# A change to a kernel

A Trainium2 kernel in raw Bass for eight cores. Each change is traced through the code before it is run; then its result is given, and at the end why.

## The inputs

From the reference program:

~~~python
kernel_name = 'mk_vit_tower_d1_tok_img1024_r4_29ede4'
~~~

The reference program's inputs, by name, type and shape, before any split over the cores:

~~~text
x: float32 [32, 3, 256, 256]
L0_tok_scharr: float32 [2, 1, 3, 3]
L0_attn_Wq: float32 [256, 1024]
L0_attn_Wk: float32 [256, 1024]
L0_attn_Wv: float32 [256, 1024]
L0_attn_W_pre_th: float32 [16, 16]
L0_attn_W_post_th: float32 [16, 16]
L0_attn_mem_k: float32 [16, 4, 64]
L0_attn_mem_v: float32 [16, 4, 64]
L0_attn_head_scale_params: float32 [1, 16, 1, 1]
L0_attn_Wg: float32 [256, 1024]
L0_attn_bg: float32 [1024]
L0_attn_Wo: float32 [1024, 256]
L0_ffn_w1: float32 [256, 1024]
L0_ffn_b1: float32 [1024]
L0_ffn_w2: float32 [1024, 256]
L0_ffn_b2: float32 [256]
~~~

## The kernel

This version passes the check below. Parts that the changes do not touch are left out, as marked.

~~~python
from contextlib import ExitStack
import concourse.bass as bass
from concourse import mybir
F32 = mybir.dt.float32
ALU = mybir.AluOpType
ACT = mybir.ActivationFunctionType
AXIS = mybir.AxisListType
P = 128
GRAY = (0.2989, 0.587, 0.114)
LN_EPS = 1e-5
NORM_EPS = 1e-12
QK_SCALE = 10.0
# ... lines 13 to 85 left out
               ("first_moments", 1), ("first_q", 0, 0), ("first_q", 0, 1), ("first_norm", 1), ("first_k", 0, 0),
               ("first_sum_q", 0), ("first_k", 0, 1), ("mem_k", 0), ("first_turn_q", 0), ("first_xn_t", 1),
               ("first_sum_k", 0), ("first_q", 1, 0), ("first_turn_k", 0), ("dots0", 0, 8), ("first_k_rows", 0),
               ("first_q", 1, 1))
class Tally:
    def __init__(self, eng):
        self.eng, self.seen = eng, {}
    def __call__(self, sem, events=1):
        self.seen[sem.name] = (sem, self.seen.get(sem.name, (sem, 0))[1] + events)
# ... lines 95 to 105 stand in the diff
    HD = H * DH
    KT = D // P
    TT = N // P
    FT = HD // P
    WF = w1.shape[1] // P
    J = MEM + N
    R = P // H
    NB = N // R
    NP = NB // 2
# ... lines 115 to 120 left out
    ORDER = [p for n in range(NP // 2) for p in (NP - 1 - n, n)]
    LAST_ORDER = ORDER[:5] + [6, 4, 7, 2, 5, 3, 9, 11, 8, 10, 12]
    assert NP == 16 and sorted(LAST_ORDER) == sorted(ORDER)
    FIRST_ORDER = [2, 6, 4, 3, 0, 5, 1, 15, 13, 14, 11, 12, 9, 10, 8, 7]
    assert sorted(FIRST_ORDER) == sorted(ORDER) and FIRST_ORDER[-1] == ORDER[-1] and LAST_ORDER[:AHEAD + 2] == ORDER[:AHEAD + 2]
    def later(s, n, order):
        return ((s + n) % NP, order if s + n < NP else ORDER)
    def before(s, order):
        return (s - 1, order) if s else (NP - 1, ORDER)
    def new_tile(s, order):
        return all((p < NP // 2) != (order[s] < NP // 2) for p in order[:s])
# ... lines 132 to 134 left out
    def negated(p):
        return any(plan(2 * p + k)[0] == "low" for k in range(2))
    def plan(b):
        n = cols(b)
        if n <= TOPK:
            return "all", 0, 0
        drop = n - TOPK
        low = drop // 8 + 1
        return ("low", low, drop % 8) if low < 8 else ("top", TOPK // 8, 7)
    with ExitStack() as ctx:
        def sb(name, shape):
            return ctx.enter_context(nc.sbuf_tensor(name, shape, F32))
        def sem(name):
            return ctx.enter_context(nc.semaphore(name))
# ... lines 149 to 158 left out
        post_mix = sb("post_mix", [P, P])
# ... lines 160 to 178 left out
        wide = sb("wide", [P, FT, N])
# ... lines 180 to 185 left out
        mix_n = sb("mix_n", [P, 2, 2, P])
# ... lines 187 to 196 left out
        top8 = sb("top8", [P, 2, 2, 8])
        cut8 = sb("cut8", [P, 2, 2, 8])
        neg_max = sb("neg_max", [P, 2, 2])
        total = sb("total", [P, 2, 2])
        inv_total = sb("inv_total", [P, 2, 2])
# ... lines 202 to 237 left out
        pool_step = sem("pool_step")
        act_step = sem("act_step")
        dve_step = sem("dve_step")
        block_step = [sem(f"block_step{k}") for k in range(2)]
        max_step = [sem(f"max_step{k}") for k in range(2)]
        sum_step = sem("sum_step")
        pe_act = [sem(f"bank{i}_full_for_act") for i in range(4)]
        pe_dve = [sem(f"bank{i}_full_for_dve") for i in range(4)]
        bank_free = [sem(f"bank{i}_free") for i in range(4)]
        first_x_here = [sem(f"first_x_here{t}") for t in range(2)]
        first_gray = sem("first_gray")
        x_here = sem("x_here")
# ... lines 250 to 255 stand in the diff
        mv_ready = sem("mv_ready")
        rstd_ready = sem("rstd_ready")
        rstd_tile = sem("rstd_tile")
        xn_tile = sem("xn_tile")
        xn_ready = sem("xn_ready")
        sum_rows_ready = sem("sum_rows_ready")
        sums_ready = sem("sums_ready")
        k_root_ready = sem("k_root_ready")
        q_root_ready = sem("q_root_ready")
# ... lines 265 to 270 left out
        h_kept = sem("h_kept")
# ... lines 272 to 284 left out
        max_ready = sem("max_ready")
        exp_ready = sem("exp_ready")
        inv_ready = sem("inv_ready")
        mix_ready = sem("mix_ready")
        pt_full = [sem(f"pt_full{k}") for k in range(2)]
# ... lines 290 to 304 left out
                return [f"{step}.{part[0]}.{part[1]}"]
            return [f"{'first_' if whose == 'first' else ''}{step}.{n}" for n in range(*part)] if step in CHUNKS else []
        def rotate(steps, among=(0, 1, 2, 3)):
            names = [u for step in steps for u in units(*step)]
            return {u: among[n % len(among)] for n, u in enumerate(names)}
        def slots(schedule):
            return [step for s in range(NP) for step in schedule[s]]
        FILL = [("first", *step) for step in FIRST_STEPS]
        TAIL = [("own", step, 1) for step in OWN_STEPS]
# ... lines 314 to 320 stand in the diff
            def batch(first, last, i):
                order, schedule = (FIRST_ORDER, FIRST_SCHEDULE) if first else (LAST_ORDER, LAST_SCHEDULE) if last else (ORDER, SCHEDULE)
                BANK.update(rotate(slots(schedule)))
# ... lines 324 to 337 stand in the diff
                after()
            steps(TAIL, B - 1)
        def hurried(step, t):
            return step == "first_norm" or step == "own_norm" and t == TT - 1
        def load_halo(eng, image):
            for dx in range(3):
                lo, hi = max(0, 1 - dx), min(D, D + 1 - dx)
                eng.dma_start(halo[dx:dx + 3 * C - 2:3, :, lo:hi], image[:, P - 1:P + 1, lo + dx - 1:hi + dx - 1]
                              ).then_inc(halo_here, 16)
        @block.sync
        def _(sp):
            tally = Tally(sp)
            def prologue():
                for r in range(2):
                    sp.sem_inc(by_row_free[r], 1)
                with nc.allow_non_contiguous_dma(reason="weights of a few hundred words, once"):
                    sp.dma_start(dots1[:, 3, 0:18],
                                   scharr.rearrange("a b c d -> (a b c d)").partition_broadcast(P)).then_inc(loaded_filters, 16)
                    sp.wait_ge(zeroed, tally(zeroed))
                    load_halo(sp, x[0])
                    for k in range(2):
                        for t, dy, col in ((0, 2, P - 1), (1, 0, 0)):
                            row = scharr[k, 0, dy:dy + 1, :]
                            taps = bass.AP(row.tensor, row.offset, [[0, C], [1, 3], [1, 1]])
                            sp.dma_start(halo_w[:, k, t, col:col + 1], taps).then_inc(loaded_halo_w, 16)
                    for n, w in enumerate((W_pre, W_post)):
                        sp.dma_start(mix_in[:, n, :], w).then_inc(loaded_pool, 16)
                    for e in range(2):
                        sp.dma_start(dots1[0:H * MEM, 5 + e, 0:DH],
                                       mem_k.rearrange("h m d -> (h m) d")).then_inc(loaded_pool, 16)
                    for n, b in enumerate((bg, b1)):
                        sp.dma_start(bias_in[FT * n:FT * n + FT], b.rearrange("(f p) -> f p", p=P)).then_inc(loaded_pool, 16)
                    sp.dma_start(head_scale_all, head_scale.rearrange("a h b c -> (a b c h)").partition_broadcast(P)
                                   ).then_inc(loaded_pool, 16)
                    sp.dma_start(b2_sb[:], b2.partition_broadcast(P)).then_inc(loaded_pool, 16)
                    sp.wait_ge(first_gray, tally(first_gray))
                sp.dma_start(wv_sb[:], Wv.rearrange("(k p) n -> p k n", p=P)).then_inc(loaded_pe, 16)
                sp.dma_start(wo_sb[:], Wo.rearrange("(f p) n -> p f n", p=P)).then_inc(loaded_wo, 16)
                for dst, src in ((wg_sb, Wg), (w1_sb, w1)):
                    sp.dma_start(dst[:], src.rearrange("(k p) n -> p k n", p=P)).then_inc(loaded_pe, 16)
                sp.dma_start(w2_sb[:], w2.rearrange("(k p) n -> p k n", p=P)).then_inc(loaded_pe, 16)
            def regroup(s, order):
                r = s % 2
                p = order[s]
                if new_tile(s, order):
                    sp.wait_ge(dots_ready, tally(dots_ready))
                sp.wait_ge(by_row_free[r], tally(by_row_free[r]))
                n = cols(2 * p + 1)
                for k in range(2):
# ... lines 387 to 389 left out
                    sp.dma_start(by_row[:, r, k, 0:n], src[i0:i0 + R, :, 0:n]).then_inc(by_row_here[r], 16)
            def background(step, i, lo=0, hi=1):
                if step == "load_x":
                    sp.wait_ge(halo_free, tally(halo_free))
                    load_halo(sp, x[i + 1])
                if step == "own_down":
                    sp.wait_ge(out_ready, tally(out_ready))
                    sp.dma_start(out[i, P * lo:P * lo + P], h_new[:, lo]).then_inc(out_stored, 16)
                if step == "add_output":
                    sp.wait_ge(out_ready, tally(out_ready))
                    sp.dma_start(out[i - 1].rearrange("(t p) d -> p t d", p=P), out_sb[:]).then_inc(out_stored, 16)
            def core(s, order, first, last):
                if s is None:
                    for n in range(AHEAD + 2):
# ... lines 404 to 410 stand in the diff
            def chain(ins):
                ins.then_inc(pool_step, 1)
                pool.wait_ge(pool_step, tally(pool_step))
            def make_gray():
                pool.wait_ge(x_here, tally(x_here, 16))
                inner = gray[:, :, 1:D + 1]
                chain(pool.tensor_scalar(inner, x_in[:, 0], GRAY[0], 1.0, ALU.mult, ALU.mult))
                for c in (1, 2):
                    chain(pool.tensor_scalar(x_in[:, c], x_in[:, c], GRAY[c], 1.0, ALU.mult, ALU.mult))
# ... lines 420 to 422 left out
            def prologue():
# ... lines 424 to 441 left out
                chain(pool.tensor_scalar(halo_w, halo_w, dots1[32:32 + 3 * C, 8, 0:1], 1.0, ALU.mult, ALU.mult))
# ... lines 443 to 453 left out
            def constants():
                pool.wait_ge(loaded_pool, tally(loaded_pool, 16 * (2 + 2 + 2 + 1 + 1)))
                pool.sem_inc(const_dve, 1)
                for n, mix in enumerate((pre_mix, post_mix)):
# ... lines 458 to 465 left out
                chain(pool.tensor_scalar(pre_mix[:], pre_mix[:], QK_SCALE, 1.0, ALU.mult, ALU.mult))
                pool.wait_ge(mv_ready, tally(mv_ready))
                mem = slice(0, H * MEM)
                chain(pool.tensor_scalar(total[mem, 0, 0:1], total[mem, 0, 0:1], NORM_EPS * NORM_EPS, 1.0, ALU.max, ALU.mult))
                chain(pool.tensor_tensor(total[mem, 0, 1:2], total[mem, 0, 0:1], power[mem, 0:1], ALU.pow))
                for e in range(2):
                    chain(pool.tensor_scalar(dots0[mem, 0, DH * e:DH * e + DH], dots1[mem, 5 + e, 0:DH], total[mem, 0, 1:2], 1.0,
                                             ALU.mult, ALU.mult))
                pool.sem_inc(const_pe, 1)
                pool.sem_inc(const_act, 1)
            def normalise_prepare(w, t0=0, t1=TT):
                pool.wait_ge(mv_ready, tally(mv_ready, t1 - t0))
                rs, sh = rstd[:, w, t0:t1], shift[:, w, t0:t1]
                chain(pool.tensor_scalar(rs, mv[:, w, t0:t1, 1], LN_EPS, 1.0, ALU.add, ALU.mult))
                chain(pool.tensor_tensor(rs, rs, power[:].to_broadcast([P, t1 - t0]), ALU.pow))
                chain(pool.tensor_tensor(sh, mv[:, w, t0:t1, 0], rs, ALU.mult))
                chain(pool.tensor_scalar(sh, sh, -1.0, 1.0, ALU.mult, ALU.mult))
                pool.sem_inc(rstd_ready, 1)
            def inverse_root(norms):
                chain(pool.tensor_scalar(norms, norms, NORM_EPS * NORM_EPS, 1.0, ALU.max, ALU.mult))
                chain(pool.tensor_tensor(norms, norms, power[:].to_broadcast([P, H]), ALU.pow))
            def spread_root(t):
                inverse_root(root_k[:, t])
                chain(pool.tensor_scalar(k_spread[:, t].rearrange("p (r h) -> p r h", h=H),
                                         root_k[:, t].unsqueeze(1).to_broadcast([P, R, H]), 1.0, 1.0, ALU.mult, ALU.mult))
            def mask_future(s, order):
                pool.wait_ge(scores_copied, tally(scores_copied))
                for k in range(2):
# ... lines 494 to 504 stand in the diff
                if s == 0 or order is FIRST_ORDER and new_tile(s, order):
                    pool.wait_ge(k_rows_ready, tally(k_rows_ready))
                pool.wait_ge(by_row_here[r], tally(by_row_here[r], 32))
                keys = by_row[:, r, :, MEM:n]
                ins = pool.tensor_tensor(keys, keys, k_rows[:, 0:n - MEM].unsqueeze(1).to_broadcast([P, 2, n - MEM]), ALU.mult)
                if s < NP - 1:
                    ins.then_inc(by_row_scaled[r], 1)
                    return
                chain(ins)
                pool.sem_inc(by_row_scaled[r], 1)
                pool.sem_inc(k_rows_free, 1)
            def core(s, order, first, last):
                if s is None:
                    scale_rows(0, order)
                    for n in range(AHEAD):
                        scale_rows(n + 1, order)
                        mask_future(n, order)
                    return
                if s + AHEAD < NP or not last:
# ... lines 524 to 530 stand in the diff
                    rs = rstd[:, 0, lo:lo + 1]
                    chain(pool.tensor_scalar(rs, mv[:, 0, lo, 1:2], LN_EPS, 1.0, ALU.add, ALU.mult))
                    chain(pool.tensor_tensor(rs, rs, power[:], ALU.pow))
                    pool.sem_inc(rstd_tile, 1)
                if step == "own_norm" and lo == 0:
                    normalise_prepare(0, lo, lo + 1)
                if step == "first_turn_q":
                    pool.wait_ge(sums_ready, tally(sums_ready))
                    inverse_root(root_q[:, lo])
# ... lines 540 to 544 left out
                if step == "scale_wo":
                    pool.wait_ge(loaded_wo, tally(loaded_wo, 16))
                    for f in range(FT):
                        chain(pool.tensor_scalar(wo_sb[:, f, :], wo_sb[:, f, :], head_scale_in[:, f:f + 1], 0.5, ALU.mult, ALU.mult))
# ... lines 549 to 558 left out
                if step == "keep_h":
                    chain(pool.tensor_copy(h_cur[:], h_new[:]))
                    pool.sem_inc(h_kept, 1)
# ... lines 562 to 568 left out
                if step == "edges" and hi == 2:
                    pool.wait_ge(abs_ready, tally(abs_ready))
# ... lines 571 to 574 left out
                if step == "root_k":
                    if lo == 0:
                        pool.wait_ge(sums_ready, tally(sums_ready))
                    for t in range(lo, hi):
                        spread_root(t)
                    if hi == TT:
                        pool.sem_inc(k_root_ready, 1)
                if step == "root_q":
                    if lo == 1:
# ... lines 584 to 590 stand in the diff
            holder = {}
            def take_bank(u):
                holder[BANK[u]] = u
                pe.wait_ge(bank_free[BANK[u]], tally(bank_free[BANK[u]]))
                return bank(u)
            def copied(u):
                if holder[BANK[u]] == u:
                    pe.wait_ge(bank_free[BANK[u]], tally.peek(bank_free[BANK[u]]))
            def prologue():
# ... lines 600 to 613 left out
            def score_products(s, order):
# ... lines 615 to 618 left out
                for at, ks, n in score_parts(p):
                    mm = pe.matmul(score_ps[r][:, at:at + len(ks) * n], pre_mix[:], by_row[:, r, ks[0]:ks[-1] + 1, 0:n],
                                   start=True, stop=True)
                mm.then_inc(score_full[r], 1)
            def post_products(s, order):
                for k in range(2):
                    b = 2 * order[s] + k
                    n = cols(b)
                    pe.wait_ge(mix_ready, tally(mix_ready))
                    pe.wait_ge(pt_free[k], tally(pt_free[k]))
                    tiles = [(j, min(j + P, n)) for j in range(0, n, P)]
                    for t, (j0, j1) in enumerate(tiles):
                        last_mm = pe.matmul(pt_ps[k][0:j1 - j0, P * t:P * t + P], probs[:, s % 2, k, j0:j1], mix_n[:, s % 2, k, :],
                                            start=True, stop=True)
                    last_mm.then_inc(pt_full[k], 1)
            def core(s, order, first, last):
# ... lines 635 to 638 left out
                if not (s == 0 and first):
                    post_products(*before(s, order))
                if s + AHEAD < NP or not last:
                    score_products(*later(s, AHEAD, order))
            def values(lo, hi):
# ... lines 644 to 647 left out
                for g in range(lo, hi):
                    u = f"values.{g}"
                    ps = take_bank(u)
                    for f in (2 * g, 2 * g + 1):
                        for n, (vals, pt, i0) in enumerate(((v_sb[:, 0], pt0, 0), (v_sb[:, 1], pt1, I1), (v_rest, pt_rest, N - R))):
# ... lines 653 to 696 left out
            def dots(name, t, heads, n):
                ps = take_bank(name)
                for at, h in enumerate(heads):
                    rows = slice(DH * (h % 2), DH * (h % 2) + DH)
                    mm = pe.matmul(ps[:, n * at:n * at + n], q_t[rows, h // 2, P * t:P * t + P], k_t[rows, h // 2, 0:n],
                                   start=True, stop=True)
                mm.then_inc(pe_act[BANK[name]], 1)
            def own_values(t):
# ... lines 705 to 711 left out
                for n in range(2):
                    u = f"own_values.{n}"
                    ps = take_bank(u)
                    for f in range(FT // 2 * n, FT // 2 * (n + 1)):
                        for at, (vals, pt, i0, i1, o0) in enumerate(parts):
                            for e in range(2):
                                h = 2 * f + e
                                o = P * (f % (FT // 2)) + o0
                                mm = pe.matmul(ps[DH * e:DH * e + DH, o:o + i1 - i0], vals[:, DH * h:DH * h + DH], pt[:, h, i0:i1],
                                               start=(at == 0), stop=(at == len(parts) - 1))
# ... lines 722 to 729 left out
            def background(step, i, lo=0, hi=1):
# ... lines 731 to 742 left out
                if step == "own_up":
                    copied("own_xn_t")
                    for n, full_sem in enumerate((pe_act, pe_dve)):
                        u = f"own_up.{n}"
                        ps = take_bank(u)
                        for at in range(WF // 2):
                            f = WF // 2 * n + at
                            for c in range(KT):
                                mm = pe.matmul(ps[:, P * at:P * at + P], w1_sb[:, c, P * f:P * f + P], xn_t[:, c, P * lo:P * lo + P],
# ... lines 752 to 843 left out
                if step in ("first_q", "first_k"):
# ... lines 845 to 850 left out
                    for at in range(FT // 2):
                        f = FT // 2 * hi + at
                        for c in range(KT):
                            mm = pe.matmul(ps[:, P * at:P * at + P], (wq_sb if step == "first_q" else wk_sb)[:, c, P * f:P * f + P],
# ... lines 855 to 865 left out
                    pe.transpose(take_bank(u)[:, 0:P], k_spread[:, lo, :], ident[:]).then_inc(pe_act[BANK[u]], 1)
                if step == "k_rows":
                    pe.wait_ge(k_root_ready, tally(k_root_ready))
                    ps = take_bank(step)
                    for t in range(TT):
                        mm = pe.transpose(ps[:, P * t:P * t + P], k_spread[:, t, :], ident[:])
                    mm.then_inc(pe_act[BANK[step]], 1)
                if step == "dots0":
                    for u in range(lo, hi):
# ... lines 875 to 881 stand in the diff
            at = {}
            def full(u):
                act.wait_ge(pe_act[BANK[u]], tally(pe_act[BANK[u]]))
                return bank(u)
            def both(ins, u, ready):
                ins.then_inc(act_step, 1)
                act.wait_ge(act_step, tally(act_step))
                act.sem_inc(bank_free[BANK[u]], 1)
                act.sem_inc(ready, 1)
            def free(ins, u):
                ins.then_inc(bank_free[BANK[u]], 1)
            def halves(ps):
                return ps[:].rearrange("p (e n) -> p e n", e=2)
            def prologue():
# ... lines 896 to 903 left out
            def constants():
                act.wait_ge(const_act, tally(const_act))
                ps = full("mem_k.0")
                act.mul(half_bg[:], ps[:, H * MEM:H * MEM + FT], 0.5)
# ... lines 908 to 912 left out
                free(ins, "mem_k.0")
            def copy_scores(s, order):
                act.wait_ge(scores_free, tally(scores_free))
                r = s % 2
                act.wait_ge(score_full[r], tally(score_full[r]))
                for at, ks, n in score_parts(order[s]):
                    ins = act.mul(scores[:, s % 4, ks[0]:ks[-1] + 1, 0:n],
                                  score_ps[r][:, at:at + len(ks) * n].rearrange("p (k n) -> p k n", n=n),
                                  -1.0 if negated(order[s]) else 1.0)
                ins.then_inc(act_step, 1)
                act.wait_ge(act_step, tally(act_step))
                act.sem_inc(score_free[r], 1)
# ... lines 925 to 931 stand in the diff
                    kind = plan(b)[0]
# ... lines 933 to 938 stand in the diff
                    n = cols(b)
                    act.wait_ge(pt_full[k], tally(pt_full[k]))
                    for t, j0 in enumerate(range(0, n, P)):
                        m = min(P, n - j0)
                        src = pt_ps[k][0:m, P * t:P * t + P].rearrange("p (r h) -> p h r", h=H)
                        dst = (pt0[0:m, :, R * b:R * b + R], pt1[0:m, :, R * b - I1:R * b - I1 + R] if b >= NB // 2 - 1 else None,
                               pt_rest)[t]
                        ins = act.copy(dst, src)
                    ins.then_inc(pt_free[k], 1)
            def core(s, order, first, last):
                if s is None:
                    for n in range(AHEAD):
                        copy_scores(n, order)
                    exponentials(0, order)
                    return
                if not (s == 0 and first):
                    copy_probs(*before(s, order))
# ... lines 956 to 963 stand in the diff
                    act.activation(xn[:, t], src[:, t], ACT.Identity, bias=shift[:, w, t:t + 1], scale=rstd[:, w, t:t + 1]
                                   ).then_inc(xn_ready, 1)
            def background(step, i, lo=0, hi=1):
                if step == "own_norm" and lo == 0:
                    act.wait_ge(rstd_ready, tally(rstd_ready))
                    act.activation(xn[:, lo], h_new[:, lo], ACT.Identity, bias=shift[:, 0, lo:lo + 1], scale=rstd[:, 0, lo:lo + 1]
                                   ).then_inc(xn_ready, 1)
                if step == "mem_k":
                    constants()
                if step == "first_edges":
# ... lines 974 to 980 stand in the diff
                    u = f"{step}.{lo}"
                    free(act.copy(xn_t[:, :, MEM + P * lo:MEM + P * lo + P], full(u)[:, 0:KT * P].rearrange("p (c n) -> p c n", c=KT)), u)
                if step in ("first_q", "first_k"):
                    toks = slice(P * lo, P * lo + P)
                    fs = slice(FT // 2 * hi, FT // 2 * (hi + 1))
                    dst = q_t if step == "first_q" else k_t[:, :, MEM:J]
                    u = f"{step}.{lo}.{hi}"
                    ps = full(u)[:].rearrange("p (f n) -> p f n", n=P)
                    act.copy(dst[:, fs, toks], ps)
                    free(act.activation(squares[step[-1]][:, fs, toks], ps, ACT.Square), u)
                if step in ("first_sum_q", "first_sum_k"):
                    u = f"{step}.{lo}"
                    toks = slice(P * lo, P * lo + P)
                    both(act.copy(sum_rows[step[-1]][:, toks], full(u)[:, toks]), u, sum_rows_ready)
                if step in ("first_turn_q", "first_turn_k"):
                    u = f"{step}.{lo}"
                    src = full(u)[:, P * lo:P * lo + P].rearrange("p (g m) -> p g m", g=4)[:, :, 0:4]
                    both(act.copy(roots[step[-1]][:, lo].rearrange("p (a g e) -> p g a e", a=2, g=4),
                                  src.rearrange("p g (a e) -> p g a e", a=2)), u, sums_ready)
                if step == "first_k_rows":
                    u = f"{step}.{lo}"
                    both(act.copy(k_rows[:, P * lo:P * lo + P], full(u)[:, 0:P]), u, k_rows_ready)
                if step == "own_xn_t":
                    ps = full(step)
                    both(act.copy(xn_t[:, :, P * lo:P * lo + P], ps[:, 0:KT * P].rearrange("p (c n) -> p c n", c=KT)), step, xn2_done)
                if step == "own_up":
                    u = "own_up.0"
                    ps = full(u)
                    for f in range(WF // 2):
                        ins = act.activation(q_t[:, f, P * lo:P * lo + P], ps[:, P * f:P * f + P], ACT.Relu, bias=b1_sb[:, f:f + 1])
                    free(ins, u)
                if step == "load_x":
# ... lines 1013 to 1018 stand in the diff
                    act.wait_ge(q_root_ready, tally(q_root_ready))
                if step == "dots1":
                    for h in range(lo, hi):
                        u = f"first_dots1.{h}" if i is None else f"dots1.{h}"
                        ps = full(u)
                        ins = act.mul(dots1[:, h, :], ps[:, 0:J], root_q[:, 1, h:h + 1])
                        both(ins, u, dots_ready) if h == H - 1 else free(ins, u)
                if step == "dots0":
                    for n in range(lo, hi):
# ... lines 1028 to 1030 left out
                        for e in range(2):
                            ins = act.mul(dots0[:, h + 2 * e, :], ps[:, J0 * e:J0 * e + J0], root_q[:, 0, h + 2 * e:h + 2 * e + 1])
                        both(ins, u, dots_ready) if n == 7 else free(ins, u)
                if step == "k_rows":
                    ps = full(step)
                    act.wait_ge(k_rows_free, tally(k_rows_free))
                    both(act.copy(k_rows[:], ps[:, 0:N]), step, k_rows_ready)
                if step == "v":
                    for n in range(lo, hi):
# ... lines 1040 to 1042 left out
                        if n == 4:
                            for g in range(4):
                                ins = act.copy(v_rest[:, HD // 4 * g:HD // 4 * (g + 1)], ps[32 * g:32 * g + REST, 0:HD // 4])
                            free(ins, u)
                            continue
                        ins = act.copy(v_sb[:, jt, 512 * half:512 * half + 512], ps[:])
                        if n != 1:
                            free(ins, u)
                            continue
                        ins.then_inc(act_step, 1)
                        act.wait_ge(act_step, tally(act_step))
# ... lines 1054 to 1056 left out
                if step == "gate":
                    for n in range(lo, hi):
# ... lines 1059 to 1064 left out
                        both(ins, u, gates_ready) if n == FT // 2 - 1 else free(ins, u)
                if step == "norm2":
                    normalise(1, h_mid)
                if step == "xn2_t":
# ... lines 1069 to 1071 left out
                    both(act.copy(xn2_t[:], halves(ps)), u, xn2_done)
                if step == "edges":
                    if lo == 0:
                        act.wait_ge(h_kept, tally(h_kept))
                    for k, dst in ((0, h_new[:]), (1, abs_v))[lo:hi]:
# ... lines 1077 to 1079 left out
                        both(ins, u, abs_ready) if k == 1 else free(ins, u)
                    if hi == 2:
                        act.sem_inc(halo_free, 1)
                if step == "ffn_up":
                    for n in range(lo, hi):
# ... lines 1085 to 1089 left out
                        free(ins, u)
                if step == "norm1":
                    normalise(0, h_new)
                if step == "xn_t":
                    free(act.copy(xn_t[:, :, MEM:J], halves(full("xn_t"))), "xn_t")
                if step in ("q", "k"):
                    dst = q_t if step == "q" else k_t[:, :, MEM:J]
                    for n in range(lo, hi):
                        u = f"{step}.{n}"
                        ps = full(u)
                        act.copy(dst[:, 2 * n:2 * n + 2], halves(ps))
                        free(act.activation(squares[step][:, 2 * n:2 * n + 2], halves(ps), ACT.Square), u)
                if step in ("sum_q", "sum_k"):
                    ps = full(step)
                    both(act.copy(sum_rows[step[-1]], ps[:, 0:N]), step, sum_rows_ready)
                if step in ("turn_q", "turn_k"):
                    ps = full(step)
                    for t in range(TT):
                        src = ps[:, P * t:P * t + P].rearrange("p (g m) -> p g m", g=4)[:, :, 0:4]
# ... lines 1109 to 1115 stand in the diff
            tally = Tally(dve)
            def full(u):
                dve.wait_ge(pe_dve[BANK[u]], tally(pe_dve[BANK[u]]))
                return bank(u)
            def make_first_gray(t):
                dve.wait_ge(first_x_here[t], tally(first_x_here[t], 16))
                inner = gray[:, t, 1:D + 1]
                dve.tensor_scalar(inner, x_in[:, 0, t], GRAY[0], None, ALU.mult).then_inc(dve_step, 1)
                for c in (1, 2):
                    dve.wait_ge(dve_step, tally(dve_step))
                    dve.scalar_tensor_tensor(out=inner, in0=x_in[:, c, t], scalar=GRAY[c], in1=inner, op0=ALU.mult, op1=ALU.add
# ... lines 1127 to 1129 left out
            def prologue():
                dve.wait_ge(loaded_filters, tally(loaded_filters, 16))
                dve.wait_ge(taps_ready, tally(taps_ready))
                for k in range(2):
                    for dy in range(3):
                        for dx in range(3):
                            tap = dots1[:, 3, 9 * k + 3 * dy + dx:9 * k + 3 * dy + dx + 1]
                            band = bands[:, k, dx, :]
                            if dy == 0:
                                ins = dve.tensor_scalar(band, dots1[:, dy, 0:P], tap, None, ALU.mult)
                            else:
                                ins = dve.scalar_tensor_tensor(out=band, in0=dots1[:, dy, 0:P], scalar=tap, in1=band,
                                                               op0=ALU.mult, op1=ALU.add)
# ... lines 1143 to 1154 left out
            def memory_norms():
                dve.wait_ge(const_dve, tally(const_dve))
                mem = slice(0, H * MEM)
                dve.scalar_tensor_tensor(out=dots0[mem, 1, 0:DH], in0=dots1[mem, 5, 0:DH], scalar=1.0,
                                         in1=dots1[mem, 5, 0:DH], op0=ALU.mult, op1=ALU.mult,
                                         accum_out=total[mem, 0, 0:1]).then_inc(mv_ready, 1)
            def views(s, order):
                p = order[s]
                return ([plan(2 * p + k) for k in range(2)],
                        [scores[:, s % 4, k, 0:cols(2 * p + k)] for k in range(2)],
                        [work[:, k, 0:cols(2 * p + k)] for k in range(2)])
            def find_max(s, order):
                plans, src, _ = views(s, order)
                dve.wait_ge(scores_ready, tally(scores_ready, 2))
                for k in range(2):
                    if plans[k][0] == "top":
                        dve.max(top8[:, s % 2, k, :], src[k]).then_inc(max_step[k], 1)
                    elif negated(order[s]):
                        dve.tensor_reduce(neg_max[:, s % 2, k:k + 1], src[k], AXIS.X, ALU.min).then_inc(max_ready, 1)
# ... lines 1174 to 1183 stand in the diff
                    if plans[k][0] == "low":
                        dve.max(cut8[:, s % 2, k, :], src[k]).then_inc(block_step[k], 1)
                    elif plans[k][0] == "top":
                        dve.match_replace(wrk[k], top8[:, s % 2, k, :], src[k], TAKEN).then_inc(block_step[k], 1)
            def find_cut(s, order):
                plans, src, wrk = views(s, order)
                for r in range(1, 8):
                    for k in range(2):
                        if r < plans[k][1] and not (r == 1 and plans[k][0] == "top"):
# ... lines 1193 to 1199 left out
            def cut_and_sum(s, order):
                p = order[s]
                dve.wait_ge(exp_ready, tally(exp_ready, 2))
                for k in range(2):
                    kind, rounds, at = plan(2 * p + k)
                    n = cols(2 * p + k)
                    if kind == "all":
# ... lines 1207 to 1209 left out
                    dve.scalar_tensor_tensor(out=pr, in0=scores[:, s % 4, k, 0:n], scalar=cut8[:, s % 2, k, at:at + 1], in1=pr,
                                             op0=ALU.is_ge if kind == "top" else ALU.is_le, op1=ALU.mult,
                                             accum_out=total[:, s % 2, k:k + 1]).then_inc(sum_step, 1)
            def give_inverse(s, order):
                summed = [k for k in range(2) if plan(2 * order[s] + k)[0] != "all"]
                if summed:
                    dve.wait_ge(sum_step, tally(sum_step, len(summed)))
                dve.reciprocal(inv_total[:, s % 2, :], total[:, s % 2, :]).then_inc(inv_ready, 1)
                dve.sem_inc(scores_free, 1)
            def core(s, order, first, last):
                new = (0, order) if s is None else later(s, 1, order)
                more = s is None or s + 1 < NP or not last
# ... lines 1222 to 1238 left out
            def gate_heads(lo, hi):
                for g in range(lo, hi):
# ... lines 1241 to 1245 left out
                    dve.scalar_tensor_tensor(out=heads_t[:, fs, :], in0=gate_t[:, fs, :], scalar=1.0,
                                             in1=ps[:].rearrange("p (f n) -> p f n", n=N), op0=ALU.add, op1=ALU.mult
                                             ).then_inc(bank_free[BANK[u]], 1)
            def background(step, i, lo=0, hi=1):
                own = slice(P * lo, P * lo + P)
                if hurried(step, lo):
                    dve.wait_ge(rstd_tile, tally(rstd_tile))
                    dve.tensor_scalar(xn[:, lo], h_new[:, lo], mv[:, 0, lo, 0:1], rstd[:, 0, lo:lo + 1], ALU.subtract, ALU.mult
                                      ).then_inc(xn_tile, 1)
                if step == "own_values":
                    for n in range(2):
                        u = f"own_values.{n}"
                        ps = full(u)
                        fs = slice(FT // 2 * n, FT // 2 * (n + 1))
                        if lo == 0 and n == 0:
                            dve.wait_ge(gates_ready, tally(gates_ready))
                        dve.scalar_tensor_tensor(out=heads_t[:, fs, own], in0=gate_t[:, fs, own], scalar=1.0,
                                                 in1=ps[:].rearrange("p (f n) -> p f n", n=P), op0=ALU.add, op1=ALU.mult
                                                 ).then_inc(bank_free[BANK[u]], 1)
# ... lines 1265 to 1271 stand in the diff
                    dve.bn_stats(stats[:, lo, :], h_new[:, lo]).then_inc(dve_step, 1)
                    dve.wait_ge(dve_step, tally(dve_step))
                    dve.bn_aggr(mv[:, 0, lo, :], stats[:, lo, :]).then_inc(mv_ready, 1)
                if step == "own_up":
                    u = "own_up.1"
                    ps = full(u)
                    for f in range(WF // 2):
                        at = WF // 2 + f
                        ins = dve.tensor_scalar(q_t[:, at, own], ps[:, P * f:P * f + P], b1_sb[:, at:at + 1], 0.0, ALU.add, ALU.max)
# ... lines 1281 to 1289 left out
                    gate_heads(lo, hi)
                if step == "add_project":
                    ps = full("project")
                    dve.wait_ge(h_moved, tally(h_moved))
                    dve.tensor_tensor(h_mid[:], h_mid[:], ps[:].rearrange("p (t d) -> p t d", t=TT), ALU.add).then_inc(dve_step, 1)
                    dve.wait_ge(dve_step, tally(dve_step))
                    dve.sem_inc(bank_free[BANK["project"]], 1)
                    moments(1, h_mid)
                if step == "moments":
# ... lines 1299 to 1305 stand in the diff
                    dve.wait_ge(dve_step, tally(dve_step))
                    dve.bn_aggr(mv[:, 0, lo, :], stats[:, lo, :]).then_inc(mv_ready, 1)
                    if lo == TT - 1:
                        dve.sem_inc(h_mid_free, 1)
                if step == "add_output":
                    u = "ffn_down"
                    ps = full(u)
                    dve.wait_ge(h_mid_ready, tally(h_mid_ready))
                    dve.tensor_tensor(out_sb[:], h_mid[:], ps[:].rearrange("p (t d) -> p t d", t=TT), ALU.add
                                      ).then_inc(dve_step, 1)
                    dve.wait_ge(dve_step, tally(dve_step))
# ... lines 1317 to 1323 stand in the diff
        "L0_ffn_w2", "L0_ffn_b2"]
def kernel(**inputs):
    import numpy as _np
    import concourse.bacc as _bacc
    from concourse import mybir as _mybir
    from concourse.bass_utils import run_bass_kernel_spmd as _run
    nc = _bacc.Bacc("TRN2", target_bir_lowering=False, num_devices=1)
    images, _, rows, width = inputs["x"].shape
    assert images % CORES == 0
    share = images // CORES
    shared, args = {}, []
    for name in _INS:
# ... lines 1336 to 1341 left out
        args.append(nc.dram_tensor(f"in_{name}_dram", shape, _mybir.dt.from_np(a.dtype), kind="ExternalInput").ap())
    out = nc.dram_tensor("out_dram", (share, rows, width), _mybir.dt.float32, kind="ExternalOutput").ap()
# ... lines 1344 to 1346 left out
    r = _run(nc, per_core, core_ids=list(range(CORES)))
    return _np.concatenate([r.results[c]["out_dram"] for c in range(CORES)], axis=0)
~~~

## The check

Each version is built for the chip and then run in the instruction-level simulator with its race detector on. The run must end, and the outputs must be finite and agree with the reference within bounds. A version can fail by a data race, a semaphore race, a deadlock, NaN or inf, wrong values, a read of memory that it has not written, or a refusal by the build. The simulator fills memory that was never written with NaN and refuses most reads of bytes that still belong to an earlier tile.

## Change 1, to the kernel above

~~~diff
--- before.py
+++ after.py
@@ -95,11 +95,6 @@
         return self.seen[sem.name][1]
     def peek(self, sem, events=1):
         return self.seen.get(sem.name, (sem, 0))[1] + events
-    def settle(self, *only):
-        for name in [s.name for s in only] or list(self.seen):
-            if name in self.seen:
-                sem, events = self.seen.pop(name)
-                self.eng.sem_inc(sem, -events)
 def vit_layer(nc, x, scharr, Wq, Wk, Wv, W_pre, W_post, mem_k, mem_v, head_scale, Wg, bg, Wo, w1, b1, w2, b2, out):
     B, C, N, D = x.shape
     H, MEM, DH = mem_k.shape
@@ -250,6 +245,7 @@
         x_used = sem("x_used")
         gray_ready = sem("gray_ready")
         halo_here = sem("halo_here")
+        first_abs = sem("first_abs")
         abs_ready = sem("abs_ready")
         h_ready = sem("h_ready")
         h_mid_ready = sem("h_mid_ready")
@@ -314,7 +310,7 @@
         BANK = {}
         def bank(u):
             return banks[BANK[u]]
-        def run(eng, settle, prologue, background, core, after=None):
+        def run(prologue, background, core, after=None):
             def steps(todo, i):
                 for whose, step, *part in todo:
                     background(step, None if whose == "first" else i, *part)
@@ -324,14 +320,12 @@
                 for s in range(NP):
                     core(s, order, first, last)
                     steps(schedule[s], i)
-                settle()
             BANK.update(rotate(FILL))
             prologue()
             steps(FILL, None)
             core(None, FIRST_ORDER, True, False)
-            settle()
             batch(True, False, 0)
-            with eng.Fori(1, B - 1) as i:
+            for i in range(1, B - 1):
                 batch(False, False, i)
             batch(False, True, B - 1)
             if after:
@@ -404,7 +398,7 @@
                         regroup(n, order)
                 elif s + AHEAD + 2 < NP or not last:
                     regroup(*later(s, AHEAD + 2, order))
-            run(sp, tally.settle, prologue, background, core)
+            run(prologue, background, core)
         @block.gpsimd
         def _(pool):
             tally = Tally(pool)
@@ -494,11 +488,6 @@
                     n = cols(2 * order[s] + k)
                     own = scores[:, s % 4, k, n - R:n]
                     pool.tensor_tensor(own, own, future[:], ALU.subtract if negated(order[s]) else ALU.add).then_inc(scores_ready, 1)
-            def normalise_mix(s):
-                pool.wait_ge(inv_ready, tally(inv_ready))
-                for k in range(2):
-                    pool.tensor_scalar(mix_n[:, s % 2, k, :], post_mix[:], inv_total[:, s % 2, k:k + 1], 1.0, ALU.mult, ALU.mult
-                                       ).then_inc(mix_ready, 1)
             def scale_rows(s, order):
                 r = s % 2
                 n = cols(2 * order[s] + 1)
@@ -524,7 +513,6 @@
                     mask_future(*later(s, AHEAD, order))
                 if s + AHEAD + 1 < NP or not last:
                     scale_rows(*later(s, AHEAD + 1, order))
-                normalise_mix(s)
             def background(step, i, lo=0, hi=1):
                 if hurried(step, lo):
                     pool.wait_ge(mv_ready, tally(mv_ready))
@@ -584,7 +572,7 @@
                         pool.wait_ge(sums_ready, tally(sums_ready))
                     inverse_root(root_q[:, lo])
                     pool.sem_inc(q_root_ready, 1)
-            run(pool, tally.settle, prologue, background, core)
+            run(prologue, background, core)
         @block.tensor
         def _(pe):
             tally = Tally(pe)
@@ -875,7 +863,7 @@
                         copied(f"first_k.0.{u // 4}" if i is None else f"k.{u // 2}")
                         h = 4 * (u // 2) + u % 2
                         dots(f"first_dots0.{u}" if i is None else f"dots0.{u}", 0, [h, h + 2], J0)
-            run(pe, tally.settle, prologue, background, core, lambda: post_products(NP - 1, LAST_ORDER))
+            run(prologue, background, core, lambda: post_products(NP - 1, LAST_ORDER))
         @block.scalar
         def _(act):
             tally = Tally(act)
@@ -925,7 +913,10 @@
                 act.sem_inc(scores_copied, 1)
                 act.sem_inc(by_row_free[r], 1)
             def exponentials(s, order):
-                act.wait_ge(max_ready, tally(max_ready, 1 if plan(2 * order[s])[0] == "top" else 2))
+                act.wait_ge(max_ready, tally(max_ready, 2))
+                if plan(2 * order[s])[0] == "top":
+                    act.mul(neg_max[:, s % 2, :], top8[:, s % 2, :, 0], -1.0).then_inc(act_step, 1)
+                    act.wait_ge(act_step, tally(act_step))
                 for k in range(2):
                     b = 2 * order[s] + k
                     n = cols(b)
@@ -933,6 +924,10 @@
                     act.activation(probs[:, s % 2, k, 0:n], scores[:, s % 4, k, 0:n], ACT.Exp,
                                    bias=neg_max[:, s % 2, k:k + 1], scale=-1.0 if negated(order[s]) else 1.0,
                                    accum_out=total[:, s % 2, k:k + 1] if kind == "all" else None).then_inc(exp_ready, 1)
+            def normalise_mix(s, order):
+                act.wait_ge(inv_ready, tally(inv_ready))
+                for k in range(2):
+                    act.mul(mix_n[:, s % 2, k, :], post_mix[:], inv_total[:, s % 2, k:k + 1]).then_inc(mix_ready, 1)
             def copy_probs(s, order):
                 for k in range(2):
                     b = 2 * order[s] + k
@@ -956,8 +951,6 @@
                 if s + AHEAD < NP or not last:
                     copy_scores(*later(s, AHEAD, order))
                 at["slot"], at["order"], at["more"] = s, order, s + 1 < NP or not last
-                if s == NP - 1:
-                    tally.settle(*pt_full)
             def normalise(w, src):
                 act.wait_ge(rstd_ready, tally(rstd_ready))
                 for t in range(TT):
@@ -974,7 +967,7 @@
                     for k, dst in enumerate((h_new, h_mid)):
                         u = f"{step}.{lo}.{k}"
                         ins = act.activation(dst[:, lo], full(u)[:, 0:D], ACT.Abs, scale=0.5)
-                        both(ins, u, abs_ready) if k == 1 else free(ins, u)
+                        both(ins, u, first_abs) if k == 1 else free(ins, u)
                     if lo == TT - 1:
                         act.sem_inc(halo_free, 1)
                 if step == "first_xn_t":
@@ -1013,6 +1006,7 @@
                     act.wait_ge(x_used, tally(x_used))
                     act.dma_start(x_in[:], x[i + 1].rearrange("c (t p) d -> p c t d", p=P)).then_inc(x_here, 16)
                 if step == "softmax":
+                    normalise_mix(at["slot"], at["order"])
                     if at["more"]:
                         exponentials(*later(at["slot"], 1, at["order"]))
                 if step in ("dots1", "dots0") and lo == 0:
@@ -1109,7 +1103,7 @@
                         ins = act.copy(roots[step[-1]][:, t].rearrange("p (a g e) -> p g a e", a=2, g=4),
                                        src.rearrange("p g (a e) -> p g a e", a=2))
                     both(ins, step, sums_ready)
-            run(act, tally.settle, prologue, background, core, lambda: copy_probs(NP - 1, LAST_ORDER))
+            run(prologue, background, core, lambda: copy_probs(NP - 1, LAST_ORDER))
             act.wait_ge(out_stored, tally(out_stored, 16 * (1 + TT)))
         @block.vector
         def _(dve):
@@ -1174,10 +1168,10 @@
                     else:
                         dve.tensor_reduce(neg_max[:, s % 2, k:k + 1], src[k], AXIS.X, ALU.max, negate=True).then_inc(max_ready, 1)
             def give_max(s, order):
-                if views(s, order)[0][0][0] == "top":
-                    for k in range(2):
+                for k, (kind, _, _) in enumerate(views(s, order)[0]):
+                    if kind == "top":
                         dve.wait_ge(max_step[k], tally(max_step[k]))
-                    dve.tensor_scalar(neg_max[:, s % 2, :], top8[:, s % 2, :, 0], -1.0, None, ALU.mult).then_inc(max_ready, 1)
+                        dve.sem_inc(max_ready, 1)
             def start_cut(s, order):
                 plans, src, wrk = views(s, order)
                 for k in range(2):
@@ -1265,7 +1259,7 @@
                 if step == "own_project":
                     ps = full(step)
                     if lo == 0:
-                        dve.wait_ge(h_kept, tally(h_kept))
+                        dve.wait_ge(h_kept, tally(h_kept, B))
                     dve.tensor_tensor(h_new[:, lo], h_cur[:, lo], ps[:, 0:D], ALU.add).then_inc(dve_step, 1)
                     dve.wait_ge(dve_step, tally(dve_step))
                     dve.sem_inc(bank_free[BANK[step]], 1)
@@ -1299,7 +1293,7 @@
                     dve.wait_ge(h_ready, tally(h_ready))
                     moments(0, h_new)
                 if step == "first_moments":
-                    dve.wait_ge(abs_ready, tally(abs_ready))
+                    dve.wait_ge(first_abs, tally(first_abs))
                     dve.tensor_tensor(h_new[:, lo], h_new[:, lo], h_mid[:, lo], ALU.add).then_inc(dve_step, 1)
                     dve.wait_ge(dve_step, tally(dve_step))
                     dve.bn_stats(stats[:, lo, :], h_new[:, lo]).then_inc(dve_step, 1)
@@ -1317,7 +1311,7 @@
                     dve.sem_inc(bank_free[BANK[u]], 1)
                     dve.sem_inc(out_ready, 1)
                     dve.sem_inc(h_mid_free, 1)
-            run(dve, tally.settle, prologue, background, core)
+            run(prologue, background, core)
 CORES = 8
 _INS = ["x", "L0_tok_scharr", "L0_attn_Wq", "L0_attn_Wk", "L0_attn_Wv", "L0_attn_W_pre_th", "L0_attn_W_post_th", "L0_attn_mem_k",
         "L0_attn_mem_v", "L0_attn_head_scale_params", "L0_attn_Wg", "L0_attn_bg", "L0_attn_Wo", "L0_ffn_w1", "L0_ffn_b1",
~~~

### Trace

1. The hunks, in order.
   - `Tally.settle` is deleted.
   - Semaphore `first_abs` is added.
   - `run` loses `eng` and `settle`, and `eng.Fori(1, B - 1)` becomes a Python `range`.
   - The SP call of `run` changes.
   - Pool loses `normalise_mix` and its call in `core`; the Pool and PE calls of `run` change.
   - ACT `exponentials` waits for 2 on `max_ready`. For a "top" pair it writes `neg_max` from `top8`.
   - ACT gains `normalise_mix`, which reads `post_mix` and `inv_total` and writes `mix_n`. It loses the `pt_full` settle.
   - `first_edges` signals `first_abs`, and DVE `first_moments` waits on it.
   - The ACT "softmax" step calls `normalise_mix`; the ACT call of `run` changes.
   - DVE `give_max` does one `sem_inc(max_ready, 1)` per "top" k.
   - `own_project` waits `tally(h_kept, B)`; the DVE call of `run` changes.

2. Does the bookkeeping work without settling? A `Tally` entry grows with every wait, and nothing now subtracts from the semaphore. For a semaphore with one waiting engine both sides therefore stay cumulative. `by_row_here[r]` takes 32 per slot, 8 slots per batch, so 256 after batch 0 and 288 at the next wait. `peek` returns the seen count plus 1, which matches a `bank_free` that is never reduced. What needs care is a semaphore awaited by two engines, since each tally then sees only its own share.

3. `abs_ready` is one. DVE waited on it in `first_moments`, Pool waits on it in "edges". Unsplit, the TT fill increments would satisfy Pool early. The diff moves the fill increments to `first_abs`, through `both(ins, u, first_abs)`, and DVE waits there with counts 1 and 2. Pool's `abs_ready` then counts only "edges". This closes.

4. `h_kept` is another. Pool increments it in "keep_h"; ACT waits in "edges" with `lo == 0`; DVE waits once, in the last batch. Formerly ACT's settled waits left 1 for DVE. With one increment per image the last reaches B, and `tally(h_kept, B)` on an empty entry gives B. The schedule table is left out, but the old 1 plus B - 1 settled events agrees.

5. `out_stored` is a third candidate. ACT ends with `tally(out_stored, 16 * (1 + TT))`, unchanged. SP adds 16 for each `add_output`, B - 1 times, and TT times in `own_down`, a total of 16 * (B - 1 + TT). The waiter that protects `out_sb` between images is in left-out lines. If it is ACT, its cumulative tally makes up the difference. If another engine, the last wait is loose for B above 2, although it guards no later instruction in the printed code. This stays a doubt rather than a finding.

6. Does the unrolled loop hand the body legal indices? `x[i + 1]` and `out[i - 1]` already receive Python integers in the first and last batches. For i = 1 the store goes to `out[0]`; for i = B - 2 the load takes `x[B - 1]`. `BANK.update` and `holder` behave as in the old trace. Legal.

7. ACT's new read of `post_mix`: Pool writes it in `constants` before `pool.sem_inc(const_act, 1)`. ACT executes `act.wait_ge(const_act, ...)` in "mem_k", which is in the fill, before any slot. The scalar operand `inv_total[:, s % 2, k:k + 1]` is a [P, 1] per-partition SBUF scale, which the Trainium skill's ScalarE page allows.

8. Reuse of `mix_n` and `inv_total`. ACT writes `mix_n[s % 2]` in slot s. PE read the s - 2 copy in `post_products`, and ACT's `copy_probs(s - 2)` in slot s - 1 waited for `pt_full`. The write is ordered after the read. For `inv_total`, DVE's reciprocal of s + 2 follows `exp_ready` of s + 2. ACT issues that exponential after `copy_probs(s)`, which follows `mix_ready` of s through PE. The read of s is complete by a chain of semaphores.

9. Can ACT's new wait deadlock? In slot 0 "softmax", ACT waits for `inv_ready` of pair 0. DVE needs `exp_ready` of pair 0, issued in `core(None)`. In slot s it needs the exponentials of s, issued in slot s - 1. PE needs `mix_ready` of s only in slot s + 1. The interior of DVE's `core` is left out, but its printed inputs for slot s come from earlier ACT steps. The last batch needs "softmax" in slot 15. The old guard `if at["more"]` would be needed only if the step exists there, so the evidence favours its presence.

10. The maximum path. For "top", DVE waits `max_step[k]` and then adds 1 for each k, and ACT waits for 2. For the other kinds two `tensor_reduce` instructions each add 1. Could a pair be mixed? The old code issued one signal from k = 0's kind and waited for 1 or 2 by the same test, so a low-then-top pair would have starved it. Columns do not decrease within a pair, so top-then-low does not arise. Two signals per pair hold on every trip.

11. Who writes `neg_max`? For "top" it is ACT, followed by a wait on `act_step` before the exponentials read it: the same-engine hazard is covered. DVE overwrites `top8[s % 2]` or `neg_max[s % 2]` only for s + 2, after `cut_and_sum(s)` waited for both `exp_ready`. ACT's multiply precedes those exponentials behind its `act_step` wait. Rounds after the first use the separate `cut8` as far as printed; the lines of `find_cut` are left out.

12. Removing the `pt_full` settle leaves `copy_probs` cumulative against PE's increments, including the final `after` call. aside, one added semaphore is small beside the 256 on the core, of which some are reserved.

13. Weighing: the two visibly shared semaphores were adapted, and the moved work has its orders. The riskiest new access is ACT's read of `top8` into `neg_max`, closed by `dve.wait_ge(max_step[k], ...)` before the `max_ready` increment and by ACT's `act_step` wait. The remaining doubt is the final `out_stored` count, which could be met by differing increments. The forecast is a pass.

Verdict before the run: it passes the check (chance of passing: 70 in 100).

### Result

The version passed the check. It also gave the right result on a Trainium2 chip.

## Why change 1 passed

A near version failed with a data race:

~~~text
RaceCondition: Single-core race (core 0)
WRITE(wide) without proper synchronization with prior op READ(wide) which is Pool instruction #93, but this WRITE is only synchronized with Pool instructions through #89.
Prior Instruction I-508 :  PL TensorTensor wait:S[abs_ready]>=1 out=[dt.float32@h_new_set:[[512, 128], [1, 512]]] in=[dt.float32@h_new_set:[[512, 128], [1, 512]], dt.float32@wide_set:[[2048, 128], [1, 512]]] op=AluOpType.add  update:S[pool_step]++1
[cut]
~~~

From that version to this one:

~~~diff
--- before.py
+++ after.py
@@ -246,4 +246,5 @@
         gray_ready = sem("gray_ready")
         halo_here = sem("halo_here")
+        first_abs = sem("first_abs")
         abs_ready = sem("abs_ready")
         h_ready = sem("h_ready")
@@ -967,5 +968,5 @@
                         u = f"{step}.{lo}.{k}"
                         ins = act.activation(dst[:, lo], full(u)[:, 0:D], ACT.Abs, scale=0.5)
-                        both(ins, u, abs_ready) if k == 1 else free(ins, u)
+                        both(ins, u, first_abs) if k == 1 else free(ins, u)
                     if lo == TT - 1:
                         act.sem_inc(halo_free, 1)
@@ -1259,5 +1260,5 @@
                     ps = full(step)
                     if lo == 0:
-                        dve.wait_ge(h_kept, tally(h_kept))
+                        dve.wait_ge(h_kept, tally(h_kept, B))
                     dve.tensor_tensor(h_new[:, lo], h_cur[:, lo], ps[:, 0:D], ALU.add).then_inc(dve_step, 1)
                     dve.wait_ge(dve_step, tally(dve_step))
@@ -1293,5 +1294,5 @@
                     moments(0, h_new)
                 if step == "first_moments":
-                    dve.wait_ge(abs_ready, tally(abs_ready))
+                    dve.wait_ge(first_abs, tally(first_abs))
                     dve.tensor_tensor(h_new[:, lo], h_new[:, lo], h_mid[:, lo], ALU.add).then_inc(dve_step, 1)
                     dve.wait_ge(dve_step, tally(dve_step))
~~~

Removing `settle` leaves every semaphore cumulative, while each `Tally` counts only its own engine's waits. A semaphore with two waiting engines is therefore where the change could most easily break. `abs_ready` was one: DVE awaited it in "first_moments" and Pool awaits it in "edges".

In the near version the fill's `both(ins, u, abs_ready)` increments stayed in the count. Pool's first `tally(abs_ready)` is 1, and the message prints exactly that: Pool `TensorTensor wait:S[abs_ready]>=1`, reading `wide`. The fill had already met that count, so Pool's add was not held for ACT's "edges" result. The message reports a WRITE of `wide` synchronized with Pool only through #89, while the read is #93. The writer is not named; likely it is ACT's "edges" activation into `abs_v`, whose definition is left out.

Here `both(ins, u, first_abs)` and `dve.wait_ge(first_abs, tally(first_abs))` give the fill its own semaphore, so `abs_ready` counts only "edges" and Pool is its only printed waiter.

`h_kept` had the same fault: Pool increments it per image and DVE waits only in the own steps. `tally(h_kept, B)` makes that wait ask for all B copies. No run shows that line's absence alone. The rule comes from the code: a tally must count every increment of the semaphore it awaits, up to the last one that its wait must follow.

The trace in hindsight. The forecast was right. Step 3 decided it, with step 4 for the second shared semaphore. Step 2's example figures are false, though its point stands: 8 slots per parity at 32 each is 256 per batch, but `core(None, FIRST_ORDER, True, False)` has already run `scale_rows` for `AHEAD + 1` slots. `AHEAD` must be at least 1, since `exponentials(0, order)` there needs a copied pair, so each parity has at least one earlier wait: Pool's tally is at least 288 after batch 0 and at least 320 at the next wait. Step 4's B assumes one "keep_h" per image; the schedule is left out. Step 5's doubt about `out_stored` is settled for the checker: the run found no fault. Step 9 took the "softmax" step in the last slot from a guess; step 11 rested partly on unseen `find_cut` lines.

To carry over. When per-loop semaphore resets are removed so that counts become cumulative, list the semaphores that more than one engine awaits or that are incremented in both prologue and loop, and check that each waiter's own tally still equals all the increments it must follow.
